# A change to a kernel

A Trainium2 kernel in raw Bass. Each change is traced through the code before it is run; then its result is given, and at the end why.

## The inputs

From the reference program:

~~~python
kernel_name = 'mk_adaln_ffn_d2_seqx_r8_da0e74'
~~~

The reference program's inputs, by name, type and shape:

~~~text
x: float32 [128, 32, 128]
fside_BxS_0: float32 [128, 32]
cond_1024: float32 [128, 128]
L0_ffn_gate_weight: float32 [8, 128]
L0_ffn_gate_bias: float32 [8]
L0_ffn_up_weights: float32 [8, 64, 128]
L0_ffn_down_weights: float32 [8, 128, 64]
L0_ffn_shared_up_weight: float32 [256, 128]
L0_ffn_shared_down_weight: float32 [128, 256]
L1_cond_Wz: float32 [256, 128]
L1_cond_bz: float32 [128]
L1_cond_Wr: float32 [256, 128]
L1_cond_br: float32 [128]
L1_cond_Wh: float32 [256, 128]
L1_cond_bh: float32 [128]
L1_cond_Wp: float32 [128, 128]
L1_cond_bp: float32 [128]
L1_ffn_ln1_w: float32 [128]
L1_ffn_ln1_b: float32 [128]
L1_ffn_w_qkv: float32 [128, 384]
L1_ffn_w_proj: float32 [128, 128]
L1_ffn_ln2_w: float32 [128]
L1_ffn_ln2_b: float32 [128]
L1_ffn_gate_w: float32 [128, 8]
L1_ffn_gate_b: float32 [8]
L1_ffn_w1: float32 [8, 128, 512]
L1_ffn_w2: float32 [8, 512, 128]
~~~

## The kernel

This version passes the check below. Parts that the changes do not touch are left out, as marked.

~~~python
import concourse.bass as bass
from concourse import mybir
from contextlib import ExitStack
F32 = mybir.dt.float32
BF16 = mybir.dt.bfloat16
I32 = mybir.dt.int32
ALU = mybir.AluOpType
ACT = mybir.ActivationFunctionType
AX = mybir.AxisListType
P = 128
B, N, D = 128, 32, 128
T = B * N
G = T // P
BG = P // N
MU, TOL, EPS, ITERS = 0.1, 1e-9, 1e-12, 31
HALF = G // 2
HB = HALF * BG
class Memory:
    def __init__(self, nc, ctx):
        self.nc, self.ctx = nc, ctx
    def sb(self, name, shape, dt=F32):
        return self.ctx.enter_context(self.nc.sbuf_tensor(name, shape, dt))
    def ps(self, name, shape, dt=F32):
        return self.ctx.enter_context(self.nc.psum_tensor(name, shape, dt))
    def sem(self, name):
        return self.ctx.enter_context(self.nc.semaphore(name))
class Chain:
    def __init__(self, eng, sem, start=0):
        self.eng, self.sem, self.n = eng, sem, start
    def step(self, ins):
        ins.then_inc(self.sem, 1)
        self.n = self.n + 1
        self.eng.wait_ge(self.sem, self.n)
def high_halves(t):
    return t[:].bitcast(BF16).rearrange("p k (m two) -> p k m two", two=2)[:, :, :, 1]
def constants(nc, mem, keep):
    ident = keep.sb("ident", [P, P])
# ... lines 38 to 42 left out
    ident_b = keep.sb("ident_b", [P, P], BF16)
    made = mem.sem("const_made")
    with nc.Block() as block:
        @block.gpsimd
        def _(pool):
# ... lines 48 to 57 left out
            for t, width in ((same_batch, N), (own_batch, 1)):
                v = t[:].rearrange("p (b n) -> p b n", n=width)
                c.step(g.memset(t[:], 1.0))
                c.step(g.affine_select(out=v, in_=v, compare_op=ALU.is_ge, fill=0.0, base=0,
                                       pattern=[[-N, BG], [0, width]], channel_multiplier=1))
                c.step(g.affine_select(out=v, in_=v, compare_op=ALU.is_ge, fill=0.0, base=N - 1,
                                       pattern=[[N, BG], [0, width]], channel_multiplier=-1))
    return ident, ident_b, same_batch, own_batch, ones, neg_tol, rounds
def sinkhorn(nc, io, consts, K, KT, u_last, v_last, early, x_n, zeros, sorted_x, cleared):
    ident, ident_b, same_batch, own_batch, ones, neg_tol, rounds = consts
    with ExitStack() as ctx:
        mem = Memory(nc, ctx)
# ... lines 70 to 85 left out
        still = mem.sb("still", [1, 2, ITERS])
# ... lines 87 to 98 left out
        Kv = K[:].rearrange("p (g m) -> p g m", m=D)
        KTv = KT[:].rearrange("p (b n) -> p b n", n=N)
        with nc.Block() as block:
            @block.sync
            def _(sp):
                sp.dma_start(KT[:], io["x_t"]).then_inc(s["xt_in"], 16)
                sp.dma_start(Kv, xv).then_inc(s["x_in"], 16)
                sp.dma_start(c_t[:], io["cond_t"]).then_inc(s["cr_in"], 16)
                sp.dma_start(r_t[:], io["r_t"]).then_inc(s["cr_in"], 16)
                sp.dma_start(early.wx[:], io["gru_wx"].rearrange("(g p) d -> p g d", p=P)).then_inc(early.gru_in, 16)
                sp.dma_start(early.wh[:], io["gru_wh"].rearrange("(g p) d -> p g d", p=P)).then_inc(early.gru_in, 16)
                sp.dma_start(early.wp[:], io["gru_wp"]).then_inc(early.gru_in, 16)
                sp.dma_start(early.bias[:], io["gru_b"]).then_inc(early.gru_in, 16)
                sp.dma_start(early.h_in[:], io["cond_t"]).then_inc(early.gru_in, 16)
# ... lines 113 to 124 stand in the diff
                nc.scalar.activation(KT[:], KT[:], ACT.Exp, scale=-1.0 / MU).then_inc(s["kt_exp"], 1)
                act.wait_ge(s["x_in"], 16)
                nc.scalar.activation(K[:], K[:], ACT.Exp, scale=-1.0 / MU).then_inc(s["k_exp"], 1)
                act.wait_ge(s["k_scaled"], 1)
                nc.scalar.copy(ktp[:, 0, :], KT[:]).then_inc(s["part1"], 1)
                act.wait_ge(s["k_scaled"], 2)
                nc.scalar.copy(kp[:, 0, :], K[:]).then_inc(s["part1"], 1)
            @block.tensor
            def _(pe):
                pe.wait_ge(s["ksum_ready"], 1)
                nc.tensor.matmul(ps_v[0][:, 0:B], ones[:], ktsum[:], start=True, stop=True).then_inc(s["sums_mm"], 1)
                pe.wait_ge(s["ksum_ready"], 2)
                nc.tensor.matmul(ps_v[1][:, 0:G], same_batch[:], ksum[:], start=True, stop=True).then_inc(s["sums_mm"], 1)
# ... lines 138 to 255 left out
        with nc.Block() as block:
            @block.tensor
            def _(pe):
                nc.tensor.matmul(ps_v[0][0:1, 0:ITERS], ones[:, 0:1], moved[:], start=True, stop=True).then_inc(s["overs"], 1)
            @block.vector
            def _(dve):
                v = nc.vector
                c = Chain(dve, s["kdone"])
                dve.wait_ge(s["overs"], 1)
                c.step(v.tensor_scalar(still[:, 0, :], ps_v[0][0:1, 0:ITERS], 0.0, float(2 * ITERS), ALU.is_gt, ALU.mult))
                c.step(v.tensor_tensor(still[:, 1, :], still[:, 0, :], rounds[:], ALU.add))
                c.step(v.tensor_reduce(stop[:], still[:, 1, :], AX.X, ALU.min))
                c.step(v.tensor_scalar(stop_i[:], stop[:], float(ITERS), None, ALU.min))
# ... lines 269 to 283 stand in the diff
        pair_lo = mem.sb("pair_lo", [P, 2 * G, 2])
        best = mem.sb("best", [P, 2 * G])
        second = mem.sb("second", [P, 2 * G])
        third = mem.sb("third", [P, 2 * G])
        gmask = mem.sb("gmask", [P, G, 2])
        eq = mem.sb("eq", [P, G, E])
# ... lines 290 to 509 stand in the diff
                            hidden(p)
                        else:
                            output(p)
                def from_x(t):
                    if t % STEPS == 0:
                        pe.wait_ge(y_read, t // STEPS + 1)
                    if t >= 1:
                        pe.wait_ge(z_done, t)
# ... lines 518 to 531 stand in the diff
                        h = h_in[:]
                    else:
                        pe.wait_ge(y_done, t)
# ... lines 535 to 603 stand in the diff
                            dve.wait_ge(h_done, q)
                        h = h_in[:]
                    else:
                        dve.wait_ge(y_done, t)
                        h = ys[:, t - 1, :]
                    tt(rh[:], gate[:, R, :], h, ALU.mult).then_inc(rh_done, 1)
                    dve.wait_ge(z_done, t + 1)
                    c.step(tt(zh[:], gate[:, Z, :], h, ALU.mult))
                    c.step(tt(kept[:], h, zh[:], ALU.subtract))
# ... lines 613 to 620 stand in the diff
        self.mean = mem.sb(name + "_mean", [P, N])
        self.var = mem.sb(name + "_var", [P, N])
        self.a = mem.sb(name + "_a", [P, N])
        self.root = mem.sb(name + "_root", [P, N])
        self.rstd = mem.sb(name + "_rstd", [P, N])
# ... lines 626 to 633 left out
        c.step(v.scalar_tensor_tensor(out=self.var[:], in0=self.var[:], scalar=1.0 / D, in1=self.a[:],
                                      op0=ALU.mult, op1=ALU.add))
# ... lines 636 to 642 left out
TC = 4
CHUNKS = N // TC
def norm_first(nc, io, consts, ys, y_nat, xn_t):
    ident = consts[0]
    with ExitStack() as ctx:
        mem = Memory(nc, ctx)
# ... lines 649 to 653 left out
        wb_in, y_mm, y_out, stats, own, rooted, xh_done, x_mm, x_out = (
            mem.sem("a_" + n) for n in ("wb_in", "y_mm", "y_out", "stats", "own", "rooted", "xh_done", "x_mm", "x_out"))
        with nc.Block() as block:
            @block.sync
            def _(sp):
                sp.dma_start(wb[:], io["ln1_wb"]).then_inc(wb_in, 16)
            @block.tensor
            def _(pe):
                for c in range(CHUNKS):
                    if c >= 2:
                        pe.wait_ge(y_out, c - 1)
                    for k in range(TC):
                        last = nc.tensor.transpose(ps_n[c % 2][:, k * D:(k + 1) * D], ys[:, c * TC + k, :], ident[:])
# ... lines 667 to 707 left out
def attention(nc, io, consts, xn_t, o_t):
    ident = consts[0]
    CB = 8
    NC = B // CB
    GR = CB // BG
    J, R, DK = 4, 4, 8
# ... lines 714 to 716 left out
        mem = Memory(nc, ctx)
# ... lines 718 to 731 left out
        ps_t = mem.ps("ps_pt", [P, J * P])
# ... lines 733 to 740 left out
            def _(sp):
                sp.dma_start(w_qkv[:].rearrange("p k d -> p (k d)"), io["w_qkv"]).then_inc(w_in, 16)
# ... lines 743 to 834 left out
                def output(c):
                    act.wait_ge(o_mm, c + 1)
                    nc.scalar.copy(o_t[:, :, bass.ds(c * CB, CB)].rearrange("p n b -> p b n"),
                                   ps_o[:, 0:CT].rearrange("p (b n) -> p b n", n=N)).then_inc(o_out, 1)
# ... lines 839 to 899 left out
E_MOE, HID = 8, 4 * D
TILES = T // P + E_MOE - 1
SLOTS = TILES * P
def project_and_route(nc, io, consts, o_t, x2, xh, slot_i, expert_i, ln2_wb):
    ident, ones = consts[0], consts[4]
    E = E_MOE
    with ExitStack() as ctx:
        mem = Memory(nc, ctx)
        st = NormStats(mem, "ln2")
        w_proj = mem.sb("w_proj", [P, D])
        gate_w = mem.sb("gate_w1", [P, E])
        gate_b = mem.sb("gate_b1", [P, E])
        prefer = mem.sb("prefer1", [P, E])
        before = mem.sb("before", [P, P])
# ... lines 914 to 916 left out
        logits = mem.sb("logits1", [P, N, E])
        top = mem.sb("top1", [P, N])
        eq = mem.sb("eq1", [P, N, E])
        hot = mem.sb("hot1", [P, N, E])
        count = mem.sb("count1", [P, E, N])
# ... lines 922 to 928 left out
        ps_p = [mem.ps(f"ps_pr{k}", [P, TC * D]) for k in range(2)]
        ps_x = [mem.ps(f"ps_xt{k}", [P, TC * B]) for k in range(2)]
        ps_l = mem.ps("ps_lg", [P, N, E])
        ps_r = mem.ps("ps_rank", [P, N, E])
        ps_c = mem.ps("ps_count", [P, N, E])
        names = ("w_in", "made", "p_mm", "x2_done", "stats", "own", "rooted", "xh_done", "x_mm", "xn_out", "l_mm",
                 "hot_done", "r_mm")
        w_in, made, p_mm, x2_done, stats, own, rooted, xh_done, x_mm, xn_out, l_mm, hot_done, r_mm = (
            mem.sem("r_" + n) for n in names)
        with nc.Block() as block:
            @block.sync
            def _(sp):
                sp.dma_start(w_proj[:], io["w_proj"]).then_inc(w_in, 16)
                sp.dma_start(gate_w[:], io["gate_w1"]).then_inc(w_in, 16)
                sp.dma_start(gate_b[:], io["gate_b1"].broadcast_to([P, E])).then_inc(w_in, 16)
                sp.dma_start(ln2_wb[:], io["ln2_wb"]).then_inc(w_in, 16)
# ... lines 945 to 987 left out
            def _(act):
                act.wait_ge(stats, 1)
                nc.scalar.activation(st.root[:], st.var[:], ACT.Sqrt).then_inc(rooted, 1)
                act.wait_ge(w_in, 64)
                for c in range(CHUNKS):
                    act.wait_ge(x_mm, c + 1)
                    if c >= 2:
                        act.wait_ge(l_mm, c - 1)
                    nc.scalar.activation(xn[:, c % 2, :], ps_x[c % 2][:], ACT.Identity, scale=ln2_wb[:, 0:1],
                                         bias=ln2_wb[:, 1:2]).then_inc(xn_out, 1)
# ... lines 998 to 1050 left out
def experts(nc, io, consts, x1, x2, xh, slot_i, expert_i, ln2_wb, w1, w2, w_ready, sorted_x, sorted_y, cleared):
    ident = consts[0]
    Q = HID // P
    LEAD = 3
    with ExitStack() as ctx:
        mem = Memory(nc, ctx)
# ... lines 1057 to 1062 left out
        ps_h = [mem.ps(f"m_h{k}", [P, HID]) for k in range(2)]
        ps_t = [mem.ps(f"m_t{k}", [P, HID]) for k in range(2)]
        ps_y = [mem.ps(f"m_y{k}", [P, 512]) for k in range(2)]
# ... lines 1066 to 1070 left out
        with nc.Block() as block:
# ... lines 1072 to 1168 left out
            def _(dve):
# ... lines 1170 to 1185 left out
                for c in range(CHUNKS):
                    here = x2[:, c * TC:(c + 1) * TC, :]
                    dve.wait_ge(r_mm, c + 1)
                    v.tensor_tensor(here, ps_h[c % 2][:].rearrange("p (t d) -> p t d", d=D), here, ALU.add).then_inc(r_out, 1)
                for c in range(CHUNKS):
                    here = x2[:, c * TC:(c + 1) * TC, :]
# ... lines 1192 to 1194 left out
                    v.tensor_tensor(here, here, xh[:, c * TC:(c + 1) * TC, :], ALU.add).then_inc(summed, 1)
        with nc.Block() as block:
            @block.sync
            def _(sp):
                for c in range(CHUNKS):
                    sp.dma_start(io["out"].rearrange("b t d -> b (t d)")[:, c * TC * D:(c + 1) * TC * D],
                                 x2[:, c * TC:(c + 1) * TC, :].rearrange("p t d -> p (t d)")).then_inc(out_done, 16)
                sp.wait_ge(out_done, 16 * CHUNKS)
def adaln_ffn(nc, io):
    with ExitStack() as ctx:
        keep = Memory(nc, ctx)
        buf_a = keep.sb("buf_a", [P, T])
        buf_b = keep.sb("buf_b", [P, T])
# ... lines 1208 to 1214 stand in the diff
        slot_i = keep.sb("slot_i", [P, N], I32)
        expert_i = keep.sb("expert_i", [P, TILES], I32)
        ln2_wb = keep.sb("ln2_wb", [P, 2])
        early = EarlyWeights(keep)
        sorted_x = nc.dram_tensor("sorted_x", (SLOTS, D), F32, kind="Internal").ap()
        sorted_y = nc.dram_tensor("sorted_y", (SLOTS, D), F32, kind="Internal").ap()
# ... lines 1221 to 1227 stand in the diff
        rows = buf_a[:].rearrange("p (t d) -> p t d", d=D)
# ... lines 1229 to 1235 stand in the diff
        experts(nc, io, consts, buf_x1, x2, rows, slot_i, expert_i, ln2_wb, w1, w2, w_ready, sorted_x, sorted_y, cleared)
def kernel(**inputs):
    import numpy as np
    import concourse.bacc as bacc
    from concourse.bass_utils import run_bass_kernel_spmd as run
# ... lines 1241 to 1243 left out
    wz, wr, wh = (a[f"L1_cond_W{k}"] for k in "zrh")
# ... lines 1245 to 1270 left out
    io = {k[3:]: nc.dram_tensor(k, v.shape, F32, kind="ExternalInput").ap() for k, v in laid.items()}
# ... lines 1272 to 1274 left out
~~~

## The check

Each version is built for the chip and then run in the instruction-level simulator with its race detector on. The run must end, and the outputs must be finite and agree with the reference within bounds. A version can fail by a data race, a semaphore race, a deadlock, NaN or inf, wrong values, a read of memory that it has not written, or a refusal by the build. The simulator fills memory that was never written with NaN and refuses most reads of bytes that still belong to an earlier tile.

## Change 1, to the kernel above

~~~diff
--- before.py
+++ after.py
@@ -113,12 +113,16 @@
                 sp.dma_start(early.up[:], io["up0_t"]).then_inc(early.ffn_in, 16)
                 sp.dma_start(early.down[:], io["down0_t"].rearrange("(j p) d -> p j d", p=P)).then_inc(early.ffn_in, 16)
                 sp.dma_start(x_n[:], io["x_nt"]).then_inc(early.ffn_in, 16)
+                sp.dma_start(early.gate_w[:], io["gate_w0_t"]).then_inc(early.gate_in, 16)
+                sp.dma_start(early.gate_b[:], io["gate_b0"].broadcast_to([P, 8])).then_inc(early.gate_in, 16)
                 sp.wait_ge(s["zeroed"], 1)
                 sp.dma_start(sorted_x.rearrange("(j p) d -> p j d", p=P),
                              zeros[:, None, :].broadcast_to([P, TILES, D])).then_inc(cleared, 16)
             @block.gpsimd
             def _(pool):
                 nc.gpsimd.memset(zeros[:], 0.0).then_inc(s["zeroed"], 1)
+                nc.gpsimd.iota(early.prefer[:], pattern=[[-1, 8]], base=8, channel_multiplier=0,
+                               allow_small_or_imprecise_dtypes=True).then_inc(early.pref, 1)
             @block.scalar
             def _(act):
                 act.wait_ge(s["xt_in"], 16)
@@ -269,15 +273,79 @@
                 k = v.value_load(stop_i[0:1, 0:1], min_val=0, max_val=ITERS)
                 c.step(v.tensor_reduce(u_last[:], u_hist[:, k + 1, :].rearrange("p (g b) -> p g b", b=BG), AX.X, ALU.add))
                 c.step(v.tensor_tensor(v_last[:], v_hist[:, k, :], c_t[:], ALU.mult))
-def plan_tokens(nc, io, consts, K, KT, u_last, v_last, cw_t, pt_n):
-    ident, ident_b = consts[0], consts[1]
+class EarlyWeights:
+    def __init__(self, mem):
+        self.wx = mem.sb("gru_wx", [P, 3, D])
+        self.wh = mem.sb("gru_wh", [P, 3, D])
+        self.wp = mem.sb("gru_wp", [P, D])
+        self.bias = mem.sb("gru_b", [P, 4])
+        self.h_in = mem.sb("h_in", [P, B])
+        self.up = mem.sb("up0", [P, 6 * P])
+        self.down = mem.sb("down0", [P, 6, D])
+        self.gate_w = mem.sb("gate_w0", [P, 8])
+        self.gate_b = mem.sb("gate_b0", [P, 8])
+        self.prefer = mem.sb("prefer0", [P, 8])
+        self.gru_in = mem.sem("gru_in")
+        self.ffn_in = mem.sem("ffn_in")
+        self.gate_in = mem.sem("gate_in")
+        self.pref = mem.sem("pref")
+class Schedule:
+    J, JR, STEPS = 6, 4, 4
+    ORDER = (4, 5, 0, 1, 2, 3)
+    QS = N // STEPS
+    PAIRS = QS * J
+    UPS_FIRST = 12
+    DOWNS_FIRST = 8
+    ACT_CAP = 3
+    RELUS = 3
+    def __init__(self):
+        ups = [("up", p) for p in range(self.UPS_FIRST, self.PAIRS)]
+        downs = [("down", p) for p in range(self.DOWNS_FIRST, self.PAIRS)]
+        left = []
+        for k in range(max(len(ups), len(downs))):
+            left += ups[k:k + 1] + downs[k:k + 1]
+        self.slots = [left[3 * t:3 * t + 3] for t in range(N)]
+        self.shared = [self.ORDER[p % self.J] >= self.JR for p in range(self.PAIRS)]
+        self.act_at = [[] for _ in range(N)]
+        self.gate_at = [[] for _ in range(N + 1)]
+        self.add_at = [[] for _ in range(N)]
+        waiting, carried = [], []
+        for t in range(N):
+            fresh = carried
+            carried = []
+            for k, (what, p) in enumerate(self.slots[t]):
+                if what == "up":
+                    (fresh if k == 0 else carried).append(p)
+                elif p % self.J == self.J - 1:
+                    self.add_at[t].append(p // self.J)
+            waiting += [("relu", p) for p in fresh] + [("square", p) for p in fresh if not self.shared[p]]
+            self.act_at[t], waiting = waiting[:self.ACT_CAP], waiting[self.ACT_CAP:]
+            self.gate_at[t + 1] = [p for what, p in self.act_at[t] if what == ("relu" if self.shared[p] else "square")]
+        assert not waiting and not carried
+        lead = list(range(self.UPS_FIRST))
+        late = [p for p in lead if not self.shared[p]]
+        self.relus = self.count([lead] + [[p for what, p in ops if what == "relu"] for ops in self.act_at])
+        self.squares = self.count([lead] + [[p for what, p in ops if what == "square"] for ops in self.act_at])
+        self.late_at = [late[self.JR + k:self.JR + k + 1] for k in range(N)]
+        self.gates = self.count([late[:self.JR]] + [x + y for x, y in zip(self.late_at, self.gate_at)])
+    def count(self, groups):
+        order = [p for group in groups for p in group]
+        return {p: k + 1 for k, p in enumerate(order)}
+def plan_ffn_gru(nc, io, consts, K, KT, u_last, v_last, pt_n, x_n, x1, ys, early, w1, w2, w_ready):
+    ident = consts[0]
     E, GE = 8, 4
     CH = 4
+    W = 512
+    CB = CH * BG
+    Z, R, C = range(3)
+    S = Schedule()
+    J, JR, STEPS, QS, PAIRS, ORDER = S.J, S.JR, S.STEPS, S.QS, S.PAIRS, S.ORDER
+    SLOTS_H = S.UPS_FIRST + 2
+    wx, wh, wp, bias, h_in, up, down = early.wx, early.wh, early.wp, early.bias, early.h_in, early.up, early.down
+    gate_w, gate_b, prefer = early.gate_w, early.gate_b, early.prefer
+    cw_d = nc.dram_tensor("cw_d", (E, T), F32, kind="Internal").ap()
     with ExitStack() as ctx:
         mem = Memory(nc, ctx)
-        gate_w = mem.sb("gate_w", [P, E])
-        gate_b = mem.sb("gate_b", [P, E])
-        prefer = mem.sb("prefer", [P, E])
         scores = mem.sb("scores", [P, G, E])
         biased = mem.sb("biased", [P, G, E])
         pair_hi = mem.sb("pair_hi", [P, 2 * G, 2])
@@ -290,220 +358,91 @@
         top = mem.sb("top", [P, G])
         hot = mem.sb("hot", [P, 2, G, E])
         cw = mem.sb("cw", [P, G, E])
-        cw_left = mem.sb("cw_left", [P, G, E])
-        cw_parts = mem.sb("cw_parts", [P, G, E, 3], BF16)
-        ps_t = [mem.ps(f"ps_t{h}", [P, 512]) for h in range(2)]
-        ps_l = mem.ps("ps_l", [P, G, E])
-        ps_c = [mem.ps(f"ps_c{h}", [3 * E, 1024], BF16) for h in range(2)]
-        gate_in, pref, scaled, t_mm, pt_ready, turned, l_mm, scored, dve_s, split, c_mm, c_copied = (
-            mem.sem(n) for n in ("gate_in", "pref", "scaled", "t_mm", "pt_ready", "pt_turned", "l_mm", "scored", "rt_dve", "split",
-                                 "c_mm", "c_copied"))
-        with nc.Block() as block:
-            @block.sync
-            def _(sp):
-                sp.dma_start(gate_w[:], io["gate_w0_t"]).then_inc(gate_in, 16)
-                sp.dma_start(gate_b[:], io["gate_b0"].broadcast_to([P, E])).then_inc(gate_in, 16)
-            @block.gpsimd
-            def _(pool):
-                nc.gpsimd.iota(prefer[:], pattern=[[-1, E]], base=E, channel_multiplier=0,
-                               allow_small_or_imprecise_dtypes=True).then_inc(pref, 1)
-            @block.tensor
-            def _(pe):
-                pe.wait_ge(gate_in, 32)
-                for c in range(G // CH):
-                    pe.wait_ge(scaled, c + 1)
-                    if c >= 2:
-                        pe.wait_ge(pt_ready, c - 1)
-                    for g in range(CH):
-                        gg = c * CH + g
-                        last = nc.tensor.transpose(ps_t[c % 2][:, g * P:(g + 1) * P], K[:, gg * P:(gg + 1) * P], ident[:])
-                    last.then_inc(t_mm, 1)
-                for c in range(G // CH):
-                    pe.wait_ge(pt_ready, c + 1)
-                    for gg in range(c * CH, (c + 1) * CH):
-                        last = nc.tensor.matmul(ps_l[:, gg, :], KT[:, gg * P:(gg + 1) * P], gate_w[:], start=True, stop=True)
-                last.then_inc(l_mm, 1)
-                pe.wait_ge(split, 1)
-                for c in range(G // 8):
-                    if c >= 2:
-                        pe.wait_ge(c_copied, c - 1)
-                    for g in range(8):
-                        last = nc.tensor.transpose(ps_c[c % 2][:, g * P:(g + 1) * P],
-                                                   cw_parts[:, c * 8 + g].rearrange("p e k -> p (e k)"), ident_b[:])
-                    last.then_inc(c_mm, 1)
-            @block.scalar
-            def _(act):
-                by_token = pt_n[:].rearrange("p (n b) -> p n b", b=B)
-                for c in range(G // CH):
-                    act.wait_ge(pt_ready, c + 1)
-                    nc.scalar.copy(by_token[:, :, c * CH * BG:(c + 1) * CH * BG].rearrange("p n b -> p b n"),
-                                   KT[:, c * CH * P:(c + 1) * CH * P].rearrange("p (b n) -> p b n", n=N)).then_inc(turned, 1)
-                act.wait_ge(l_mm, 1)
-                nc.scalar.activation(scores[:], ps_l[:], ACT.Sigmoid).then_inc(scored, 1)
-                cw_by_token = cw_t[:].rearrange("e (n b) -> e n b", b=B)
-                for c in range(G // 8):
-                    act.wait_ge(c_mm, c + 1)
-                    nc.scalar.copy(cw_by_token[:, :, c * 8 * BG:(c + 1) * 8 * BG].rearrange("e n b -> e b n"),
-                                   ps_c[c % 2][:].rearrange("e (b n) -> e b n", n=N)).then_inc(c_copied, 1)
-            @block.vector
-            def _(dve):
-                v = nc.vector
-                Kv = K[:].rearrange("p (g m) -> p g m", m=D)
-                W = CH * P
-                NB = CH * BG
-                for c in range(G // CH + 1):
-                    if c < G // CH:
-                        v.tensor_tensor(Kv[:, c * CH:(c + 1) * CH, :], Kv[:, c * CH:(c + 1) * CH, :],
-                                        u_last[:, c * CH:(c + 1) * CH, None].broadcast_to([P, CH, D]),
-                                        ALU.mult).then_inc(scaled, 1)
-                    if c >= 1:
-                        b = c - 1
-                        dve.wait_ge(t_mm, b + 1)
-                        v.tensor_tensor(KT[:, b * W:(b + 1) * W].rearrange("p (b n) -> p b n", n=N),
-                                        ps_t[b % 2][:].rearrange("p (b n) -> p b n", n=N),
-                                        v_last[:, b * NB:(b + 1) * NB, None].broadcast_to([P, NB, N]),
-                                        ALU.mult).then_inc(pt_ready, 1)
-                c = Chain(dve, dve_s)
-                dve.wait_ge(scored, 1)
-                dve.wait_ge(pref, 1)
-                dve.wait_ge(gate_in, 32)
-                c.step(v.tensor_tensor(biased[:], scores[:], gate_b[:, None, :].broadcast_to([P, G, E]), ALU.add))
-                quad = biased[:].rearrange("p g (q h w) -> p (g q) h w", q=2, w=2)
-                c.step(v.tensor_tensor(pair_hi[:], quad[:, :, :, 0], quad[:, :, :, 1], ALU.max))
-                c.step(v.tensor_tensor(pair_lo[:], quad[:, :, :, 0], quad[:, :, :, 1], ALU.min))
-                c.step(v.tensor_tensor(best[:], pair_hi[:, :, 0], pair_hi[:, :, 1], ALU.max))
-                c.step(v.tensor_tensor(second[:], pair_hi[:, :, 0], pair_hi[:, :, 1], ALU.min))
-                c.step(v.tensor_tensor(third[:], pair_lo[:, :, 0], pair_lo[:, :, 1], ALU.max))
-                c.step(v.tensor_tensor(second[:], second[:], third[:], ALU.max))
-                c.step(v.tensor_tensor(best[:], best[:], second[:], ALU.add))
-                gs = best[:].rearrange("p (g q) -> p g q", q=2)
-                c.step(v.tensor_tensor(gmask[:, :, 0], gs[:, :, 0], gs[:, :, 1], ALU.is_ge))
-                c.step(v.tensor_tensor(gmask[:, :, 1], gs[:, :, 0], gs[:, :, 1], ALU.is_lt))
-                c.step(v.tensor_tensor(biased[:].rearrange("p g (q w) -> p (g q) w", q=2),
-                                       biased[:].rearrange("p g (q w) -> p (g q) w", q=2),
-                                       gmask[:].rearrange("p g q -> p (g q)")[:, :, None].broadcast_to([P, 2 * G, GE]), ALU.mult))
-                for n in range(2):
-                    c.step(v.tensor_reduce(top[:], biased[:], AX.X, ALU.max))
-                    c.step(v.tensor_tensor(eq[:], biased[:], top[:, :, None].broadcast_to([P, G, E]), ALU.is_equal))
-                    c.step(v.tensor_tensor(eq[:], eq[:], prefer[:, None, :].broadcast_to([P, G, E]), ALU.mult))
-                    c.step(v.tensor_reduce(top[:], eq[:], AX.X, ALU.max))
-                    c.step(v.tensor_tensor(hot[:, n], eq[:], top[:, :, None].broadcast_to([P, G, E]), ALU.is_equal))
-                    if n == 0:
-                        c.step(v.scalar_tensor_tensor(out=biased[:], in0=hot[:, 0], scalar=-1e30, in1=biased[:],
-                                                      op0=ALU.mult, op1=ALU.add))
-                c.step(v.tensor_tensor(hot[:, 0], hot[:, 0], hot[:, 1], ALU.add))
-                c.step(v.tensor_tensor(cw[:], hot[:, 0], scores[:], ALU.mult))
-                c.step(v.tensor_reduce(top[:], cw[:], AX.X, ALU.add))
-                c.step(v.tensor_scalar(top[:], top[:], 1e-20, None, ALU.add))
-                c.step(v.reciprocal(top[:], top[:]))
-                c.step(v.tensor_tensor(cw[:], cw[:], top[:, :, None].broadcast_to([P, G, E]), ALU.mult))
-                c.step(v.tensor_scalar(cw[:], cw[:], 2.5, None, ALU.mult))
-                c.step(v.tensor_copy(cw_parts[:, :, :, 0], cw[:]))
-                c.step(v.tensor_tensor(cw_left[:], cw[:], cw_parts[:, :, :, 0], ALU.subtract))
-                c.step(v.tensor_copy(cw_parts[:, :, :, 1], cw_left[:]))
-                v.tensor_tensor(cw_parts[:, :, :, 2], cw_left[:], cw_parts[:, :, :, 1], ALU.subtract).then_inc(split, 1)
-class EarlyWeights:
-    def __init__(self, mem):
-        self.wx = mem.sb("gru_wx", [P, 3, D])
-        self.wh = mem.sb("gru_wh", [P, 3, D])
-        self.wp = mem.sb("gru_wp", [P, D])
-        self.bias = mem.sb("gru_b", [P, 4])
-        self.h_in = mem.sb("h_in", [P, B])
-        self.up = mem.sb("up0", [P, 6 * P])
-        self.down = mem.sb("down0", [P, 6, D])
-        self.gru_in = mem.sem("gru_in")
-        self.ffn_in = mem.sem("ffn_in")
-def ffn_and_gru(nc, io, pt_n, x_n, cw_t, x1, ys, early, w1, w2, w_ready):
-    J, JR, W = 6, 4, 512
-    STEPS = 4
-    QS = N // STEPS
-    PAIRS = QS * J
-    AHEAD = J + 2
-    LAG = 2
-    Z, R, C = range(3)
-    wx, wh, wp, bias, h_in, up, down = early.wx, early.wh, early.wp, early.bias, early.h_in, early.up, early.down
-    with ExitStack() as ctx:
-        mem = Memory(nc, ctx)
-        spread = mem.sb("spread", [24, JR, 2, 64], BF16)
-        relu = mem.sb("relu", [P, 3, W])
-        rc = mem.sb("rc", [P, 2, W])
-        gated = mem.sb("gated", [P, 3, W])
+        relu = mem.sb("relu", [P, S.RELUS, W])
+        act2 = mem.sb("act2", [P, SLOTS_H, W])
+        cw_b = mem.sb("cw_b", [P, 2, JR, W])
         gate = mem.sb("gate", [P, 3, B])
         rh = mem.sb("rh", [P, B])
         zh = mem.sb("zh", [P, B])
         kept = mem.sb("kept", [P, B])
         fresh = mem.sb("fresh", [P, B])
-        ps_h = [mem.ps(f"ps_h{h}", [P, W]) for h in range(2)]
-        ps_cw = mem.ps("ps_cw", [P, W])
-        ps_y = mem.ps("ps_y", [P, W])
+        ps_h = [mem.ps(f"ps_h{k}", [P, W]) for k in range(2)]
+        ps_y = [mem.ps(f"ps_y{k}", [P, W]) for k in range(2)]
         ps_r = mem.ps("ps_gr", [P, 512])
         ps_z = mem.ps("ps_gz", [P, 512])
         ps_c = [mem.ps(f"ps_gc{k}", [P, 512]) for k in range(2)]
         ps_p = ps_c[1]
-        made, h_mm, cw_mm, y_mm, h_read, cw_read, g_ready, y_read = (
-            mem.sem("f_" + n) for n in ("made", "h_mm", "cw_mm", "y_mm", "h_read", "cw_read", "g_ready", "y_read"))
+        ps_t = ps_c
+        ps_l = ps_r[:, 0:G * E].rearrange("p (g e) -> p g e", e=E)
+        ps_w = (ps_z, ps_c[0], ps_c[1])
+        cw_t = K[0:E, :]
+        cw_nb = cw_t.rearrange("e (n b) -> e n b", b=B)
+        pt_nb = pt_n[:].rearrange("p (n b) -> p n b", b=B)
+        scaled, t_mm, pt_ready, turned, l_mm, scored, dve_s, weighed, w_mm, w_even, w_odd, w_out, w_back0, w_back1 = (
+            mem.sem("p_" + n) for n in ("scaled", "t_mm", "pt_ready", "turned", "l_mm", "scored", "dve", "weighed", "w_mm",
+                                        "w_even", "w_odd", "w_out", "w_back0", "w_back1"))
+        w_back = (w_back0, w_back1)
+        h_mm, y_mm, relu_done, squared, gated, y_read = (
+            mem.sem("f_" + n) for n in ("h_mm", "y_mm", "relu_done", "squared", "gated", "y_read"))
         gates_mm, c_mm, p_mm, r_done, z_done, c_done, h_done, rh_done, y_done, own = (
             mem.sem("g_" + n) for n in ("gates_mm", "c_mm", "p_mm", "r_done", "z_done", "c_done", "h_done", "rh_done",
                                         "y_done", "own"))
-        def in_step(t):
-            first = (t // STEPS) * J + AHEAD
-            slots = []
-            for n in range(3 * (t % STEPS), 3 * (t % STEPS) + 3):
-                p = first + n // 2
-                if n % 2 == 0:
-                    slots.append(("up", p + LAG))
-                else:
-                    slots.append(("down", p))
-            real = [x if x[1] < PAIRS else None for x in slots]
-            return [x for x in real[:1] if x], [x for x in real[1:] if x]
-        lead = [("up", p) for p in range(LAG)]
-        for p in range(AHEAD):
-            lead += [("up", p + LAG), ("down", p)]
         with nc.Block() as block:
             @block.sync
             def _(sp):
-                sp.dma_start(w1[:], io["w1"]).then_inc(w_ready, 16)
-                sp.dma_start(w2[:], io["w2"]).then_inc(w_ready, 16)
-            @block.gpsimd
-            def _(pool):
-                g = nc.gpsimd
-                c = Chain(pool, made)
-                c.step(g.memset(spread[:], 1.0))
-                c.step(g.affine_select(out=spread[:], in_=spread[:], compare_op=ALU.is_ge, fill=0.0, base=0,
-                                       pattern=[[-6, JR], [-3, 2], [0, 64]], channel_multiplier=1))
-                c.step(g.affine_select(out=spread[:], in_=spread[:], compare_op=ALU.is_ge, fill=0.0, base=2,
-                                       pattern=[[6, JR], [3, 2], [0, 64]], channel_multiplier=-1))
-                for p in range(PAIRS):
-                    q, j = divmod(p, J)
-                    pool.wait_ge(h_read, p + 1)
-                    if p >= 3:
-                        pool.wait_ge(y_mm, p - 2)
-                    other = relu[:, p % 3, :]
-                    if j < JR:
-                        pool.wait_ge(cw_read, q * JR + j + 1)
-                        other = rc[:, j % 2, :]
-                    g.tensor_tensor(gated[:, p % 3, :], relu[:, p % 3, :], other, ALU.mult).then_inc(g_ready, 1)
+                sp.wait_ge(w_even, G // CH // 2)
+                sp.wait_ge(w_odd, G // CH // 2)
+                sp.dma_start(cw_d[:, 0:2 * W], cw_t[:, 0:2 * W]).then_inc(w_out, 16)
+                sp.dma_start(cw_d[:, 2 * W:T], cw_t[:, 2 * W:T]).then_inc(w_out, 16)
+                for q in range(QS):
+                    tok = slice(q * W, (q + 1) * W)
+                    sp.wait_ge(w_out, 32)
+                    if q >= 2:
+                        sp.wait_ge(gated, S.gates[(q - 1) * J - 1])
+                    for half in range(2):
+                        sp.dma_start(cw_b[half * 64:half * 64 + 64, q % 2],
+                                     cw_d[:, tok].rearrange("(j h) w -> h j w", h=2)[half][None].broadcast_to([64, JR, W])
+                                     ).then_inc(w_back[q % 2], 16)
+                    if q == 1:
+                        sp.dma_start(w1[:], io["w1"]).then_inc(w_ready, 16)
+                        sp.dma_start(w2[:], io["w2"]).then_inc(w_ready, 16)
             @block.tensor
             def _(pe):
                 mm = nc.tensor.matmul
+                def turn_plan(c):
+                    pe.wait_ge(scaled, c + 1)
+                    if c >= 2:
+                        pe.wait_ge(pt_ready, c - 1)
+                    for gg in range(c * CH, (c + 1) * CH):
+                        last = nc.tensor.transpose(ps_t[c % 2][:, (gg - c * CH) * P:(gg - c * CH + 1) * P],
+                                                   K[:, gg * P:(gg + 1) * P], ident[:])
+                    last.then_inc(t_mm, 1)
+                def logits(c):
+                    pe.wait_ge(pt_ready, c + 1)
+                    for gg in range(c * CH, (c + 1) * CH):
+                        last = mm(ps_l[:, gg, :], KT[:, gg * P:(gg + 1) * P], gate_w[:], start=True, stop=True)
+                    last.then_inc(l_mm, 1)
+                def turn_weights(c):
+                    if c >= 3:
+                        pe.wait_ge(w_odd if c % 2 == 0 else w_even, (c - 3) // 2 + 1)
+                    for g in range(CH):
+                        last = nc.tensor.transpose(ps_w[c % 3][0:E, g * P:(g + 1) * P], cw[:, c * CH + g, :], ident[:])
+                    last.then_inc(w_mm, 1)
                 def hidden(p):
-                    q, j = divmod(p, J)
-                    tok = slice(q * W, (q + 1) * W)
+                    q, k = divmod(p, J)
+                    j = ORDER[k]
                     if p >= 2:
-                        pe.wait_ge(h_read, p - 1)
-                    mm(ps_h[p % 2][:], up[:, j * P:(j + 1) * P], pt_n[:, tok], start=True, stop=True).then_inc(h_mm, 1)
-                    if j < JR:
-                        r = q * JR + j
-                        if r >= 1:
-                            pe.wait_ge(cw_read, r)
-                        mm(ps_cw[:], spread[:, j].rearrange("p a b -> p (a b)"), cw_t[:, tok],
-                           start=True, stop=True).then_inc(cw_mm, 1)
+                        pe.wait_ge(relu_done, S.relus[p - 2])
+                    mm(ps_h[p % 2][:], up[:, j * P:(j + 1) * P], pt_n[:, q * W:(q + 1) * W], start=True, stop=True).then_inc(h_mm, 1)
                 def output(p):
-                    q, j = divmod(p, J)
-                    if j == 0 and q >= 1:
-                        pe.wait_ge(y_read, q)
-                    pe.wait_ge(g_ready, p + 1)
-                    mm(ps_y[:], down[:, j, :], gated[:, p % 3, :], start=j == 0, stop=j == J - 1).then_inc(y_mm, 1)
+                    q, k = divmod(p, J)
+                    if k == 0 and q >= 2:
+                        pe.wait_ge(y_read, q - 1)
+                    if p < S.UPS_FIRST and S.shared[p]:
+                        pe.wait_ge(squared, S.squares[p])
+                    else:
+                        pe.wait_ge(gated, S.gates[p])
+                    mm(ps_y[q % 2][:], down[:, ORDER[k], :], act2[:, p % SLOTS_H, :], start=k == 0, stop=k == J - 1).then_inc(y_mm, 1)
                 def ffn(slots):
                     for what, p in slots:
                         if what == "up":
@@ -518,14 +457,29 @@
                     mm(ps_r[:, 0:B], wx[:, R, :], x1[:, t, :], start=True, stop=False)
                     mm(ps_z[:, 0:B], wx[:, Z, :], x1[:, t, :], start=True, stop=False)
                     mm(ps_c[t % 2][:, 0:B], wx[:, C, :], x1[:, t, :], start=True, stop=False)
+                pe.wait_ge(early.gate_in, 32)
+                for c in range(G // CH):
+                    turn_plan(c)
+                    if c >= 1:
+                        logits(c - 1)
+                logits(G // CH - 1)
                 pe.wait_ge(early.ffn_in, 48)
-                pe.wait_ge(made, 3)
-                ffn(lead)
+                pe.wait_ge(turned, G // CH)
+                for p in range(S.UPS_FIRST):
+                    hidden(p)
+                for p in (0, 1):
+                    output(p)
+                pe.wait_ge(weighed, 1)
+                pe.wait_ge(scored, 1)
+                for c in range(G // CH):
+                    turn_weights(c)
+                for p in range(2, S.DOWNS_FIRST):
+                    output(p)
                 pe.wait_ge(early.gru_in, 80)
                 from_x(0)
                 for t in range(N):
                     q, k = divmod(t, STEPS)
-                    before, after = in_step(t)
+                    slots = S.slots[t]
                     if k == 0:
                         if q >= 1:
                             pe.wait_ge(h_done, q)
@@ -535,69 +489,148 @@
                         h = ys[:, t - 1, :]
                     mm(ps_r[:, 0:B], wh[:, R, :], h, start=False, stop=True).then_inc(gates_mm, 1)
                     mm(ps_z[:, 0:B], wh[:, Z, :], h, start=False, stop=True).then_inc(gates_mm, 1)
-                    ffn(before)
+                    ffn(slots[:1])
                     pe.wait_ge(rh_done, t + 1)
                     mm(ps_c[t % 2][:, 0:B], wh[:, C, :], rh[:], start=False, stop=True).then_inc(c_mm, 1)
                     if t + 1 < N:
                         from_x(t + 1)
-                    if k < STEPS - 1:
-                        ffn(after)
-                    else:
-                        ffn(after[:1])
-                        if q < QS - 1:
-                            pe.wait_ge(y_done, t + 1)
-                            mm(ps_p[:, 0:B], wp[:], ys[:, t, :], start=True, stop=True).then_inc(p_mm, 1)
-                        ffn(after[1:])
+                    ffn(slots[1:2])
+                    if k == STEPS - 1 and q < QS - 1:
+                        pe.wait_ge(y_done, t + 1)
+                        mm(ps_p[:, 0:B], wp[:], ys[:, t, :], start=True, stop=True).then_inc(p_mm, 1)
+                    ffn(slots[2:])
             @block.scalar
             def _(act):
                 fn = nc.scalar.activation
-                def ffn(slots):
-                    for what, p in slots:
-                        if what == "up":
-                            act.wait_ge(h_mm, p + 1)
-                            if p >= 3:
-                                act.wait_ge(g_ready, p - 2)
-                            fn(relu[:, p % 3, :], ps_h[p % 2][:], ACT.Relu).then_inc(h_read, 1)
-                ffn(lead)
+                def rectify(p):
+                    act.wait_ge(h_mm, p + 1)
+                    if p >= S.RELUS:
+                        before = p - S.RELUS
+                        if before in S.squares:
+                            act.wait_ge(squared, S.squares[before])
+                        else:
+                            act.wait_ge(gated, S.gates[before])
+                    fn(relu[:, p % S.RELUS, :], ps_h[p % 2][:], ACT.Relu).then_inc(relu_done, 1)
+                def square(p):
+                    act.wait_ge(relu_done, S.relus[p])
+                    if p >= SLOTS_H:
+                        act.wait_ge(y_mm, p - SLOTS_H + 1)
+                    fn(act2[:, p % SLOTS_H, :], relu[:, p % S.RELUS, :], ACT.Square).then_inc(squared, 1)
+                def ffn(ops):
+                    for what, p in ops:
+                        if what == "relu":
+                            rectify(p)
+                        else:
+                            square(p)
+                for c in range(G // CH):
+                    act.wait_ge(pt_ready, c + 1)
+                    nc.scalar.copy(pt_nb[:, :, c * CB:(c + 1) * CB].rearrange("p n b -> p b n"),
+                                   KT[:, c * CH * P:(c + 1) * CH * P].rearrange("p (b n) -> p b n", n=N)).then_inc(turned, 1)
+                act.wait_ge(l_mm, G // CH)
+                fn(scores[:], ps_l, ACT.Sigmoid).then_inc(scored, 1)
+                for p in range(S.UPS_FIRST):
+                    rectify(p)
+                    square(p)
+                for c in range(0, G // CH, 2):
+                    act.wait_ge(w_mm, c + 1)
+                    nc.scalar.copy(cw_nb[:, :, c * CB:(c + 1) * CB],
+                                   ps_w[c % 3][0:E, :].rearrange("e (b n) -> e n b", n=N)).then_inc(w_even, 1)
                 act.wait_ge(early.gru_in, 80)
                 for t in range(N):
                     q, k = divmod(t, STEPS)
-                    before, after = in_step(t)
                     act.wait_ge(gates_mm, t * 2 + 1)
                     fn(gate[:, R, :], ps_r[:, 0:B], ACT.Sigmoid, bias=bias[:, R:R + 1]).then_inc(r_done, 1)
                     act.wait_ge(gates_mm, t * 2 + 2)
                     fn(gate[:, Z, :], ps_z[:, 0:B], ACT.Sigmoid, bias=bias[:, Z:Z + 1]).then_inc(z_done, 1)
-                    ffn(before)
                     act.wait_ge(c_mm, t + 1)
                     fn(gate[:, C, :], ps_c[t % 2][:, 0:B], ACT.Tanh, bias=bias[:, C:C + 1]).then_inc(c_done, 1)
-                    ffn(after)
+                    ops = S.act_at[t]
                     if k == STEPS - 1 and q < QS - 1:
+                        ffn(ops[:1])
                         act.wait_ge(p_mm, q + 1)
                         fn(h_in[:], ps_p[:, 0:B], ACT.Tanh, bias=bias[:, 3:4]).then_inc(h_done, 1)
+                        ffn(ops[1:])
+                    else:
+                        ffn(ops)
             @block.vector
             def _(dve):
-                tt = nc.vector.tensor_tensor
-                def ffn(slots):
-                    for what, p in slots:
-                        q, j = divmod(p, J)
-                        if what == "up" and j < JR:
-                            r = q * JR + j
-                            dve.wait_ge(h_read, p + 1)
-                            dve.wait_ge(cw_mm, r + 1)
-                            if p >= 2:
-                                dve.wait_ge(g_ready, p - 1)
-                            tt(rc[:, j % 2, :], relu[:, p % 3, :], ps_cw[:], ALU.mult).then_inc(cw_read, 1)
-                        if what == "down" and j == J - 1:
-                            dve.wait_ge(y_mm, p + 1)
-                            tt(x1[:, q * STEPS:(q + 1) * STEPS, :].rearrange("p n b -> p (n b)"), ps_y[:],
-                               x_n[:, q * W:(q + 1) * W], ALU.add).then_inc(y_read, 1)
+                v = nc.vector
+                tt = v.tensor_tensor
+                def gating(p):
+                    q, k = divmod(p, J)
+                    here = act2[:, p % SLOTS_H, :]
+                    if S.shared[p]:
+                        dve.wait_ge(relu_done, S.relus[p])
+                        if p >= SLOTS_H:
+                            dve.wait_ge(y_mm, p - SLOTS_H + 1)
+                        r = relu[:, p % S.RELUS, :]
+                        tt(here, r, r, ALU.mult).then_inc(gated, 1)
+                    else:
+                        dve.wait_ge(squared, S.squares[p])
+                        dve.wait_ge(w_back[q % 2], 32 * (q // 2) + 32)
+                        tt(here, here, cw_b[:, q % 2, ORDER[k], :], ALU.mult).then_inc(gated, 1)
+                def add(q):
+                    dve.wait_ge(y_mm, (q + 1) * J)
+                    tt(x1[:, q * STEPS:(q + 1) * STEPS, :].rearrange("p n b -> p (n b)"), ps_y[q % 2][:],
+                       x_n[:, q * W:(q + 1) * W], ALU.add).then_inc(y_read, 1)
+                Kv = K[:].rearrange("p (g m) -> p g m", m=D)
+                for c in range(G // CH + 1):
+                    if c < G // CH:
+                        tt(Kv[:, c * CH:(c + 1) * CH, :], Kv[:, c * CH:(c + 1) * CH, :],
+                           u_last[:, c * CH:(c + 1) * CH, None].broadcast_to([P, CH, D]), ALU.mult).then_inc(scaled, 1)
+                    if c >= 1:
+                        b = c - 1
+                        dve.wait_ge(t_mm, b + 1)
+                        tt(KT[:, b * W:(b + 1) * W].rearrange("p (b n) -> p b n", n=N),
+                           ps_t[b % 2][:].rearrange("p (b n) -> p b n", n=N),
+                           v_last[:, b * CB:(b + 1) * CB, None].broadcast_to([P, CB, N]), ALU.mult).then_inc(pt_ready, 1)
+                c = Chain(dve, dve_s)
+                dve.wait_ge(early.pref, 1)
+                dve.wait_ge(early.gate_in, 32)
+                dve.wait_ge(scored, 1)
+                c.step(tt(biased[:], scores[:], gate_b[:, None, :].broadcast_to([P, G, E]), ALU.add))
+                quad = biased[:].rearrange("p g (q h w) -> p (g q) h w", q=2, w=2)
+                c.step(tt(pair_hi[:], quad[:, :, :, 0], quad[:, :, :, 1], ALU.max))
+                c.step(tt(pair_lo[:], quad[:, :, :, 0], quad[:, :, :, 1], ALU.min))
+                c.step(tt(best[:], pair_hi[:, :, 0], pair_hi[:, :, 1], ALU.max))
+                c.step(tt(second[:], pair_hi[:, :, 0], pair_hi[:, :, 1], ALU.min))
+                c.step(tt(third[:], pair_lo[:, :, 0], pair_lo[:, :, 1], ALU.max))
+                c.step(tt(second[:], second[:], third[:], ALU.max))
+                c.step(tt(best[:], best[:], second[:], ALU.add))
+                gs = best[:].rearrange("p (g q) -> p g q", q=2)
+                c.step(tt(gmask[:, :, 0], gs[:, :, 0], gs[:, :, 1], ALU.is_ge))
+                c.step(tt(gmask[:, :, 1], gs[:, :, 0], gs[:, :, 1], ALU.is_lt))
+                c.step(tt(biased[:].rearrange("p g (q w) -> p (g q) w", q=2),
+                          biased[:].rearrange("p g (q w) -> p (g q) w", q=2),
+                          gmask[:].rearrange("p g q -> p (g q)")[:, :, None].broadcast_to([P, 2 * G, GE]), ALU.mult))
+                for n in range(2):
+                    c.step(v.tensor_reduce(top[:], biased[:], AX.X, ALU.max))
+                    c.step(tt(eq[:], biased[:], top[:, :, None].broadcast_to([P, G, E]), ALU.is_equal))
+                    c.step(tt(eq[:], eq[:], prefer[:, None, :].broadcast_to([P, G, E]), ALU.mult))
+                    c.step(v.tensor_reduce(top[:], eq[:], AX.X, ALU.max))
+                    c.step(tt(hot[:, n], eq[:], top[:, :, None].broadcast_to([P, G, E]), ALU.is_equal))
+                    if n == 0:
+                        c.step(v.scalar_tensor_tensor(out=biased[:], in0=hot[:, 0], scalar=-1e30, in1=biased[:],
+                                                      op0=ALU.mult, op1=ALU.add))
+                c.step(tt(hot[:, 0], hot[:, 0], hot[:, 1], ALU.add))
+                c.step(tt(cw[:], hot[:, 0], scores[:], ALU.mult))
+                c.step(v.tensor_reduce(top[:], cw[:], AX.X, ALU.add))
+                c.step(v.tensor_scalar(top[:], top[:], 1e-20, None, ALU.add))
+                c.step(v.reciprocal(top[:], top[:]))
+                v.scalar_tensor_tensor(out=cw[:], in0=cw[:], scalar=2.5, in1=top[:, :, None].broadcast_to([P, G, E]),
+                                       op0=ALU.mult, op1=ALU.mult).then_inc(weighed, 1)
+                for b in range(1, G // CH, 2):
+                    dve.wait_ge(w_mm, b + 1)
+                    v.tensor_copy(cw_nb[:, :, b * CB:(b + 1) * CB],
+                                  ps_w[b % 3][0:E, :].rearrange("e (b n) -> e n b", n=N)).then_inc(w_odd, 1)
                 dve.wait_ge(early.ffn_in, 48)
-                ffn(lead)
+                for p in range(2, J):
+                    gating(p)
+                add(0)
                 dve.wait_ge(early.gru_in, 80)
                 c = Chain(dve, own)
                 for t in range(N):
                     q, k = divmod(t, STEPS)
-                    before, after = in_step(t)
                     dve.wait_ge(r_done, t + 1)
                     if k == 0:
                         if q >= 1:
@@ -613,8 +646,10 @@
                     dve.wait_ge(c_done, t + 1)
                     c.step(tt(fresh[:], gate[:, Z, :], gate[:, C, :], ALU.mult))
                     tt(ys[:, t, :], kept[:], fresh[:], ALU.add).then_inc(y_done, 1)
-                    ffn(before)
-                    ffn(after)
+                    for p in S.late_at[t] + S.gate_at[t]:
+                        gating(p)
+                    for n in S.add_at[t]:
+                        add(n)
 class NormStats:
     def __init__(self, mem, name):
         self.six = mem.sb(name + "_six", [P, N, 6])
@@ -1208,7 +1243,6 @@
         buf_x1 = keep.sb("x1", [P, N, B])
         buf_c = keep.sb("buf_c", [P, T])
         buf_d = keep.sb("buf_d", [P, T])
-        cw_t = keep.sb("cw_t", [24, T], BF16)
         u_last = keep.sb("u_last", [P, G])
         v_last = keep.sb("v_last", [P, B])
         zeros = keep.sb("zeros", [P, D])
@@ -1221,7 +1255,6 @@
         cleared, w_ready = keep.sem("cleared"), keep.sem("w_ready")
         consts = constants(nc, keep, keep)
         sinkhorn(nc, io, consts, buf_a, buf_b, u_last, v_last, early, buf_d, zeros, sorted_x, cleared)
-        plan_tokens(nc, io, consts, buf_a, buf_b, u_last, v_last, cw_t, buf_c)
         w1 = keep.sb("w1", [P, E_MOE * HID])
         w2 = keep.sb("w2", [P, E_MOE * HID])
         ys = buf_a[:].rearrange("p (t b) -> p t b", b=B)
@@ -1229,7 +1262,7 @@
         x2 = buf_b[:].rearrange("p (t d) -> p t d", d=D)
         xn_t = buf_c[:].rearrange("p (b n) -> p b n", n=N)
         o_t = buf_d[:].rearrange("p (n b) -> p n b", b=B)
-        ffn_and_gru(nc, io, buf_c, buf_d, cw_t, buf_x1, ys, early, w1, w2, w_ready)
+        plan_ffn_gru(nc, io, consts, buf_a, buf_b, u_last, v_last, buf_c, buf_d, buf_x1, ys, early, w1, w2, w_ready)
         norm_first(nc, io, consts, ys, x2, xn_t)
         attention(nc, io, consts, xn_t, o_t)
         project_and_route(nc, io, consts, o_t, x2, rows, slot_i, expert_i, ln2_wb)
~~~

### Trace

1. The diff, hunk by hunk.
 - `sinkhorn` sync and gpsimd: two loads into `early.gate_w` and `early.gate_b` on `gate_in`; an iota into `early.prefer` on `pref`.
 - `plan_tokens` is removed; `EarlyWeights` moves and gains three tiles and two semaphores. New `Schedule` tables: `slots`, `act_at`, `gate_at`, `late_at`, `add_at`, `relus`, `squares`, `gates`.
 - `plan_ffn_gru`: new `act2` (14 slots), `cw_b`, DRAM `cw_d`; PSUM `ps_h`×2, `ps_y`×2, `ps_r`, `ps_z`, `ps_c`×2, with aliases `ps_t`, `ps_l`, `ps_w`; `cw_t` becomes `K[0:E, :]`.
 - Sync, tensor, scalar and vector streams are rewritten on `scaled`, `t_mm`, `w_even`, `w_odd`, `w_out`, `w_back`, `relu_done`, `squared`, `gated`, `y_mm`.
 - `adaln_ffn`: the `cw_t` tile and the `plan_tokens` call go.

2. Early operands. The two gate loads give `gate_in` 32, and both PE and DVE wait for 32. `prefer` is written by the iota and DVE waits `early.pref, 1`. Three small tiles of 32 bytes a partition add 96 bytes. Closed.

3. PSUM count: 2+2+1+1+2 = 8 tiles of 512 fp32, one bank each. All 8 banks are used; it fits. `ps_l` needs 32·8 = 256 columns of `ps_r`, which fits.

4. SBUF. Five 16 KiB buffers make 80 KiB and `w1`, `w2` 32 KiB. `act2` is 28 KiB, `cw_b` 16, `relu` 6, routing tiles about 8, GRU tiles 3.5, early tiles about 10, constants a few. The sum is near 186 KiB, well under about 208 KiB.

5. Is a plan bank overwritten before it is read? `turn_plan(c)` for c≥2 waits `pt_ready, c - 1`, which covers the reader of chunk c-2. `turn_weights` rotates over three banks: c=3 waits `w_even` 1 (chunk 0), c=4 `w_odd` 1 (chunk 1), c=5 `w_even` 2 (chunk 2), c=6 `w_odd` 2 (chunk 3), c=7 `w_even` 3 (chunk 4). Each names the previous occupant's reader. `logits(7)` had already waited `pt_ready` 8, so `ps_c` was free. Closed.

6. Writing `cw_t` over `K`: the PE transposes of `K` precede the weight transposes on PE, and matmuls complete in program order as the Trainium skill's TensorE page states. Both writers wait on `w_mm`. ACT takes chunks 0,2,4,6 and DVE 1,3,5,7, with disjoint columns. SP waits for 4 and 4 before reading. Closed.

7. `cw_b`: SP waits `w_out, 32` before the read-back, the full count of both stores. Each q adds 32 to `w_back[q % 2]`. For q=2, SP first waits `gated, S.gates[5]`, whose producer had itself waited for the earlier 32. Half 0 receives experts 0,2,4,6 and half 1 receives 1,3,5,7, matching the removed spread matrix (expert 2j+h). Closed.

8. Lead phase. QS=8, PAIRS=48. Pairs with p%6 in {0,1} are shared. ACT rectifies and squares 0..11 in turn. `hidden(2)` waits `relu_done` 1, and so on to 11. PE `output(0)` and `output(1)` wait `squared` 1 and 2. `weighed` depends only on `scored`, so it arrives. ACT ends its lead and then does the `w_even` copies; PE feeds these through `w_mm`. DVE then runs `for p in range(2, J): gating(p)`, giving `gated` 1..4, then `add(0)` at `y_mm` 6. PE outputs 2..7 use `gates` 1..4 for 2..5 and `squares` 7 and 8 for 6 and 7. The lead drains.

9. Are the banks free for `from_x(0)`? It waits `y_read` 1. `output(2)` waited on `gated` 1, which followed `w_back`, hence `w_even` 4 and `w_odd` 4. All the `ps_w` reads are done, and `scored` covers `ps_r`. Closed.

10. The tables. `left` is up12, down8, up13, down9, up14, down10, up15, down11, up16, down12... Hence `slots[0]` = [up12, down8, up13], `slots[1]` = [down9, up14, down10], `slots[2]` = [up15, down11, up16]. The last entries are down44..46 at t=24 and down47 at t=25, so 32 steps hold all 76.
 `late` = [2,3,4,5,8,9,10,11]. `late_at[0]` = [8], `late_at[1]` = [9], `late_at[2]` = [10], `late_at[3]` = [11].
 `act_at[0]` = [relu 12], so `gate_at[1]` = [12]; `gate_at[0]` is empty.
 `gates`: 2,3,4,5 → 1..4; 8 → 5; 9 → 6; 12 → 7.

11. Step t=0. PE issues the gate matmuls and up12, waits `rh_done` 1, issues the candidate matmul (`c_mm` 1), runs `from_x(1)` on `z_done` 1, then down8 waits `gated` 5. DVE reaches `gating(8)` after `c_done` 1, which ACT gives after `c_mm` 1. That matmul was issued before down8, so `gated` becomes 5 and PE goes on to up13.

12. Step t=1, first slot. Can down9 be met? PE issues the two gate matmuls (`gates_mm` 4), then `ffn(slots[:1])` is `output(9)`. Pair 9 has k=3, `ORDER[3]` = 1, so it is not shared, and the branch taken is `pe.wait_ge(gated, S.gates[p])`, a wait for 6.
 DVE has made 5 increments: four before the loop and `gating(8)` at the end of t=0. The sixth is `gating(9)` from `for p in S.late_at[t] + S.gate_at[t]` at t=1, placed after `dve.wait_ge(c_done, t + 1)`, a wait for 2.
 `c_done` 2 comes from ACT's Tanh, behind `act.wait_ge(c_mm, t + 1)`, a wait for 2.
 `c_mm` 2 is the increment of `mm(ps_c[t % 2][:, 0:B], wh[:, C, :], rh[:], ...)` at t=1, which PE's stream places after `ffn(slots[:1])`.
 The circle is PE on `gated` 6, DVE on `c_done` 2, ACT on `c_mm` 2, PE. Each wait stands ahead of the needed instruction in its own engine's stream.

13. Could another increment lift `gated` to 6? Only `gating` increments it, only DVE calls `gating`, and DVE's next call is 9 itself. SP only waits on `gated`. Nothing breaks the circle.

14. Is this an artefact of the tables that later steps share? down12 at t=3, slot 0, needs `gate_at[1]`; down15 at t=5, slot 0, needs `gate_at[4]`; down18 at t=7, slot 0, needs `gate_at[5]`. Those first-slot downs use gating from an earlier step and would pass. down10 (t=1, slot 2) needs `late_at[2]`, at the end of t=2: this is a second circle, since DVE's step 2 needs gate matmuls that PE issues only after down10. down11 at t=2, slot 1, needs `late_at[3]` and fails likewise.

15. Weighing. Everything before t=1 is ordered: banks, the `cw_d` round trip, `cw_b` and the relu slots all have named waits. No value or memory fault was found before that point. The hang at down9 is independent of timing and comes first, with down10 and down11 behind it. The forecast is a deadlock in the second GRU step.

Verdict before the run: it deadlocks (chance of passing: 3 in 100).

### Result

The version deadlocked.

~~~text
DeadlockException: Deadlock detected!
simulate(): machine quiescent with 43 timeline(s) still parked — deadlock:
  core 0 I-1442: parked on SemWait { wait: SyncWait { sync_type: semaphore, id: 154, ant_name: Some("g_c_mm"), wait_mode: sem_ge_imm, wait_value: Some(2), wait_reg: None }, receive_overhead_ns: 8 }
  core 0 I-1945: parked on SemWait { wait: SyncWait { sync_type: semaphore, id: 158, ant_name: Some("g_c_done"), wait_mode: sem_ge_imm, wait_value: Some(2), wait_reg: None }, receive_overhead_ns: 7 }
  core 0 I-2450: parked on SemWait { wait: SyncWait { sync_type: semaphore, id: 96, ant_name: Some("barrier_Pool_Activation_PE_DVE_SP_gather"), wait_mode: sem_ge_imm, wait_value: Some(4), wait_reg: None }, receive_overhead_ns: 8 }
  core 0 I-689: parked on SemWait { wait: SyncWait { sync_type: semaphore, id: 151, ant_name: Some("f_gated"), wait_mode: sem_ge_imm, wait_value: Some(10), wait_reg: None }, receive_overhead_ns: 0 }
  core 0 I-898: parked on SemWait { wait: SyncWait { sync_type: semaphore, id: 151, ant_name: Some("f_gated"), wait_mode: sem_ge_imm, wait_value: Some(6), wait_reg: None }, receive_overhead_ns: 29 }
[cut]
~~~

## Trying a fix

Step 12 found it: PE parks on `f_gated` 6, DVE on `g_c_done` 2, ACT on `g_c_mm` 2. `late_at` must supply pairs 9 to 11 sooner. The same slip stands at t=25: down47 is first, but `gate_at[25]` holds 47, so a first-slot down must follow the candidate matmul.

~~~diff
--- before.py
+++ after.py
@@ -327,5 +327,5 @@
         self.relus = self.count([lead] + [[p for what, p in ops if what == "relu"] for ops in self.act_at])
         self.squares = self.count([lead] + [[p for what, p in ops if what == "square"] for ops in self.act_at])
-        self.late_at = [late[self.JR + k:self.JR + k + 1] for k in range(N)]
+        self.late_at = [late[self.JR + 2 * k:self.JR + 2 * k + 2] for k in range(N)]
         self.gates = self.count([late[:self.JR]] + [x + y for x, y in zip(self.late_at, self.gate_at)])
     def count(self, groups):
@@ -490,10 +490,11 @@
                     mm(ps_r[:, 0:B], wh[:, R, :], h, start=False, stop=True).then_inc(gates_mm, 1)
                     mm(ps_z[:, 0:B], wh[:, Z, :], h, start=False, stop=True).then_inc(gates_mm, 1)
-                    ffn(slots[:1])
+                    head = 1 if slots and slots[0][0] == "up" else 0
+                    ffn(slots[:head])
                     pe.wait_ge(rh_done, t + 1)
                     mm(ps_c[t % 2][:, 0:B], wh[:, C, :], rh[:], start=False, stop=True).then_inc(c_mm, 1)
                     if t + 1 < N:
                         from_x(t + 1)
-                    ffn(slots[1:2])
+                    ffn(slots[head:2])
                     if k == STEPS - 1 and q < QS - 1:
                         pe.wait_ge(y_done, t + 1)
~~~

Pairs 8 and 9 are gated at t=0, 10 and 11 at t=1, as counts 5 to 8. Down10 follows `c_mm` 2, down11 comes a step later, and down47 now follows `c_mm` 26. Each remaining wait recounts to an earlier producer. Matmul order among ups and downs is unchanged, and `S.gates` recounts itself, SP's waits included. The risk left is a race or value fault in the rewritten streams that the hang hid. Chance of passing: 86 in 100.

The patched version passed the check.

The patched version passed and was not run on a chip. The patch cures the fault, with more order than needed. The first try's "a first-slot down must follow the candidate matmul" is too wide: of 14 such downs only down47 needs it, since `late_at[0]` now gates pair 9. The other 13 give up their place before that matmul. Gating pair 47 at t=24 in the tables would spare them. No run tested a hunk alone.

## Why change 1 failed

The rule comes from the code: each engine's stream waits in order, so a wait must not stand ahead of an instruction that its own increment depends on. Before the change, the GPSIMD stream did the gating multiply and signalled `g_ready`. Its own waits name no GRU semaphore, though the `cw_read` that it needs for the pairs that are not shared comes from DVE, from pair 12 on inside the loop and behind `c_done`. From pair 2 on each up stood five slots ahead of its down, at least one step of three slots, so that DVE work belonged to an earlier step or to the lead, and a down in slot 0 closed no circle. A chip would hang too (not run): the Trainium skill's page on debugging hangs lists an unsatisfiable set of semaphore waits as a cause.

The trace in hindsight. The forecast of a deadlock was right, and steps 12 and 13 decided it. The recounts of `gates` for 8, 9 and 12 and of the slots of down44 to down47 hold. Step 14 found the down10 and down11 circles, which no run reached. It sampled only down12, down15 and down18 afterwards, so it missed the down47 circle at t=25, though step 10 had placed that slot. Step 8 says that `weighed` depends only on `scored`, but DVE also waits for `early.pref` and `early.gate_in` there; step 2 had found both met. The message settles that the lead phase drains, since ScalarE got to its wait for `c_mm` 2. The patched version passed with all of these places mended together, so its run does not show any one of them alone.

To carry over. When generated tables place work on in-order engine streams inside a recurrent loop, compare for every item the consumer's step and slot with the producer's, at the first steps and at the tail, including which side of the loop's own dependency each stands on.
